# A change to a kernel

A Trainium2 kernel in raw Bass. Each change is traced through the code before it is run; then its result is given, and at the end why.

## The inputs

From the reference program:

~~~python
kernel_name = 'mk_seq_postln_d1_jaxref_r2_29f903'
_drawn_inputs = setup_inputs
def setup_inputs(seed: int=0):
    np.random.seed(seed)
    _w = jnp.asarray
    def _L0_attn_setup():
        import jax, jax.numpy as jnp
        import numpy as np
        B, S, D = (8, 2048, 512)
        H, DK, DV, L = (8, 64, 64, 128)
        key = jax.random.key(seed)
        ks = jax.random.split(key, 6)
        x = jax.random.normal(ks[0], (B, S, D), dtype=jnp.float32)
        sd = 1.0 / np.sqrt(D)
        Wq = jax.random.normal(ks[1], (D, H * DK), dtype=jnp.float32) * sd
        Wk = jax.random.normal(ks[2], (D, H * DK), dtype=jnp.float32) * sd
        Wv = jax.random.normal(ks[3], (D, H * DV), dtype=jnp.float32) * sd
        betas = jax.random.normal(ks[4], (1, H, 1, DV), dtype=jnp.float32)
        Wo = jax.random.normal(ks[5], (H * DV, D), dtype=jnp.float32) * (1.0 / np.sqrt(H * DV))
        return {'x': x, 'Wq': Wq, 'Wk': Wk, 'Wv': Wv, 'betas': betas, 'Wo': Wo}
    _L0_attn_in = _L0_attn_setup()
    def _L0_ffn_setup():
        import jax, jax.numpy as jnp
        import numpy as np
        EPS = 1e-05
        def _quantize(W):
            gamma = jnp.mean(jnp.abs(W))
            return jnp.clip(jnp.round(W / (gamma + EPS)), -1.0, 1.0)
        key = jax.random.key(seed)
        k_x, k_w1, k_b1, k_w2, k_b2 = jax.random.split(key, 5)
        n_embd = 512
        d_ff = 4 * n_embd
        B, S = (4, 2048)
        bound1 = 1.0 / np.sqrt(n_embd)
        bound2 = 1.0 / np.sqrt(d_ff)
        x = jax.random.normal(k_x, (B, S, n_embd), dtype=jnp.float32)
        W1 = jax.random.uniform(k_w1, (d_ff, n_embd), jnp.float32, -bound1, bound1)
        b1 = jax.random.uniform(k_b1, (d_ff,), jnp.float32, -bound1, bound1)
        W2 = jax.random.uniform(k_w2, (n_embd, d_ff), jnp.float32, -bound2, bound2)
        b2 = jax.random.uniform(k_b2, (n_embd,), jnp.float32, -bound2, bound2)
        return {'x': x, 'W1': W1, 'b1': b1, 'W2': W2, 'b2': b2}
    _L0_ffn_in = _L0_ffn_setup()
    _d = {'L0_attn_x': _L0_attn_in['x'], 'L0_attn_Wq': _L0_attn_in['Wq'], 'L0_attn_Wk': _L0_attn_in['Wk'], 'L0_attn_Wv': _L0_attn_in['Wv'], 'L0_attn_betas': _L0_attn_in['betas'], 'L0_attn_Wo': _L0_attn_in['Wo'], 'L0_ffn_W1': _L0_ffn_in['W1'], 'L0_ffn_b1': _L0_ffn_in['b1'], 'L0_ffn_W2': _L0_ffn_in['W2'], 'L0_ffn_b2': _L0_ffn_in['b2']}
    _x0 = _d['L0_attn_x']
    _d['L0_attn_x'] = jax.random.normal(jax.random.fold_in(jax.random.key(seed), 1), (8, 1024, 512), dtype=_x0.dtype)
    del _x0
    return _d
def setup_inputs(seed=0):
    import zlib
    import numpy as np
    out = dict(_drawn_inputs(seed))
    spreads = {}
    factors = {'L0_ffn_b1': 43.484, 'L0_ffn_b2': 64.0}
    for name, (base, spread) in spreads.items():
        noise = np.random.default_rng([zlib.crc32(name.encode()), seed]).standard_normal(out[name].shape)
        drawn = base * np.exp(spread * noise) if base else spread * noise
        out[name] = jnp.asarray(drawn.astype(out[name].dtype))
    for name, factor in factors.items():
        out[name] = (out[name] * factor).astype(out[name].dtype)
    return out
~~~

## The kernel

This version passes the check below. Parts that the changes do not touch are left out, as marked.

~~~python
from contextlib import ExitStack
import concourse.bass as bass
import concourse.mybir as mybir
ALU = mybir.AluOpType
ACT = mybir.ActivationFunctionType
F32 = mybir.dt.float32
F16 = mybir.dt.float16
BF16 = mybir.dt.bfloat16
U32 = mybir.dt.uint32
AX_X = mybir.AxisListType.X
AX_XY = mybir.AxisListType.XY
P = 128
EXPONENT = 0x7F800000
EPS = 1e-5
TG = 2
LIVE = 2
NX = 4
NH32 = 4
PIECES = 4
NBLOCKS = 32
SEMAPHORES = """
    ident half ident16 ones bload
    wmax wrow wchain wall wscale wsplit_hi wsplit thr_row thr_all thr_chain threshold wsum above below below_pool
    wturn wput bias_turn bias_col bias_max bias_row bias_cell bias_all hs_chain hscale gate_exp gate_chain gates
    amax amax_row amax_cell amax_all xscale sc0 sc1 sc2
# ... lines 26 to 32 stand in the diff
    B, S, D = x.shape
    H, DV = betas.shape[1], betas.shape[3]
    DK = Wq.shape[1] // H
    F = W1.shape[0]
    KT = D // P
    FT = F // P
    NPAIR = H * DK // P
    NSEG = S // P
    GT = TG * P
    NG = B // TG * NSEG
    DV1 = DV + 1
    assert DK == DV == 64 and D == 512 and H == 8 and B % (TG * LIVE) == 0 and S % P == 0
    ctx = ExitStack()
    with ctx:
        def sb(name, shape, dt=F32):
            return ctx.enter_context(nc.sbuf_tensor(name, shape, dt))
        sem = {n: ctx.enter_context(nc.semaphore("s_" + n)) for n in SEMAPHORES.split()}
        s_raw = [ctx.enter_context(nc.semaphore(f"s_raw{i}")) for i in range(8)]
# ... lines 51 to 56 stand in the diff
        w_hi = {n: sb(f"w{n}_hi", [P, KT, D], F16) for n in "kqvo"}
        w_lo = {n: sb(f"w{n}_lo", [P, KT, D], F16) for n in "kqvo"}
        w1t = sb("w1t", [P, KT, F], F16)
        w2t = sb("w2t", [P, FT, D], F16)
        arena = sb("arena", [P, 4, 2048], F32)
        ident32 = sb("ident32", [P, P])
        ident16 = sb("ident16", [P, P], F16)
        minus16 = sb("minus16", [P, P], F16)
# ... lines 65 to 73 left out
        rows = sb("rows", [P, NX, TG, D])
# ... lines 75 to 80 left out
        sq_t = sb("sq_t", [P, NPAIR, GT])
# ... lines 82 to 84 left out
        v_hi = sb("v_hi", [P, TG, D], F16)
        v_lo = sb("v_lo", [P, TG, D], F16)
        v1 = sb("v1", [P, TG, H, DV1])
        sk = sb("sk", [P, TG, H * DK])
        prob = sb("prob", [P, TG, H, P])
        pt_hi = sb("pt_hi", [P, TG, H, P], F16)
# ... lines 91 to 99 stand in the diff
        inv_sum = sb("inv_sum", [P, TG, H])
        dot_scale = sb("dot_scale", [P, TG, H])
        inv_den = sb("inv_den", [P, TG, H])
# ... lines 103 to 109 left out
        rstd = sb("rstd", [P, 2, TG])
        flat = arena[:].rearrange("p a b -> p (a b)")
# ... lines 112 to 121 stand in the diff
        W_AT = {n: i for i, n in enumerate("kqvo")}
        INV_W = {"k": 0, "q": 1, "v": 2, "o": 3}
# ... lines 124 to 131 left out
        (G_ALL, G_POW, G_INV, G_SCALE, G_Q, G_K, G_V, G_EXP, G_V11, G_RUN, G_AINV, G_ASCALE, G_WO) = range(13)
        def w(i):
            return ws[:, i:i + 1]
        def gcol(g, i):
            return gs[:, g, i:i + 1]
        W_ORDER = "kvqo"
        SUM_ORDER = [(1, 1), (1, 3), (1, 0), (1, 2), (2, 0), (2, 2), (2, 3), (2, 1)]
        def place(g):
            half, r = divmod(g, LIVE * NSEG)
            seg, live = divmod(r, LIVE)
            return half * LIVE * TG + live * TG, seg, live
        def by_t(g, t):
            return TG * g + t + 1
        def by_half(g, t, half):
            return 4 * g + 2 * t + half + 1
# ... lines 147 to 159 left out
        bank_of = {}
        block = ctx.enter_context(nc.Block())
        @block.tensor
        def _(pe):
            turn = [0]
            bank_free = {}
            def take(job):
                b = 2 + turn[0] % 4
                turn[0] += 1
                bank_of[job] = b
                if b in bank_free:
                    pe.wait_ge(*bank_free[b])
                return b
            def project_qk(g, n, j):
# ... lines 174 to 181 left out
                for c in range(2):
                    cols = slice((2 * j + c) * P, (2 * j + c + 1) * P)
# ... lines 184 to 202 left out
            def scores(g, t):
# ... lines 204 to 210 left out
                toks = slice(t * P, (t + 1) * P)
# ... lines 212 to 221 left out
            def turn_p(g, t, half):
# ... lines 223 to 230 left out
                bank_free[b] = (sem["pt"], by_half(g, t, half))
            def turn_sk(g, t):
                if g >= NG:
                    return
                b = take(("sk", g, t))
                pe.wait_ge(sem["elu"], 4 * g + 2)
                for c in range(NPAIR):
                    ins = pe.transpose(banks[b][:, c * P:(c + 1) * P], sk_t[:, c, t * P:(t + 1) * P], ident32[:])
                ins.then_inc(sem["skturn"], 1)
                bank_free[b] = (sem["skrow"], by_t(g, t))
            def read_memory(g, t):
# ... lines 242 to 260 stand in the diff
                b = take(("pv", g, t))
                ps = banks[b][:].rearrange("p (h v) -> p h v", h=H)
                pe.wait_ge(sem["pt"], by_half(g, t, 1))
                pe.wait_ge(sem["v"], by_t(g, t))
                for h in range(H):
                    cols = slice(h * DV, (h + 1) * DV)
                    at = h % 2 * NPAIR + h // 2
                    pe.matmul(ps[:, h], pt_hi[:, t, at], v_hi[:, t, cols], start=True, stop=False)
                    pe.matmul(ps[:, h], pt_hi[:, t, at], v_lo[:, t, cols], start=False, stop=False)
                    ins = pe.matmul(ps[:, h], pt_lo[:, t, at], v_hi[:, t, cols], start=False, stop=True)
                ins.then_inc(sem["pv"], 1)
                bank_free[b] = (sem["attd"], by_t(g, t))
# ... lines 273 to 323 stand in the diff
                n = 8 * g + j
                ps = banks[n % 2][:].rearrange("p (c t) -> p c t", c=2)
                if n < 2:
# ... lines 327 to 338 stand in the diff
                    return
                own = 6 + t
                toks = slice(t * P, (t + 1) * P)
                if piece == 0 and g:
                    pe.wait_ge(sem["res1"], by_t(g - 1, t))
                elif piece == 0:
# ... lines 345 to 389 left out
            def turn_w(n):
# ... lines 391 to 400 left out
                for j in range(4):
                    cols = slice(j * P, (j + 1) * P)
                    pe.matmul(ps[:, j], wabove[:, n % 2, cols], ident16[:], start=True, stop=False)
                    ins = pe.matmul(ps[:, j], wbelow[:, n % 2, cols], minus16[:], start=False, stop=True)
                ins.then_inc(sem["wturn"], 1)
# ... lines 406 to 437 left out
            turn_p(0, 1, 0)
# ... lines 439 to 445 stand in the diff
            turn_w(7)
# ... lines 447 to 456 left out
            for g in range(1, NG + 2):
                ffn_up(g - 2, 6)
# ... lines 459 to 465 stand in the diff
                    turn_w(20)
# ... lines 467 to 469 left out
                ffn_down(g - 2, 0, 1)
# ... lines 471 to 477 stand in the diff
                    turn_w(24)
# ... lines 479 to 491 left out
                ffn_down(g - 2, 1, 1)
# ... lines 493 to 499 stand in the diff
                ffn_down(g - 2, 1, 3)
# ... lines 501 to 510 left out
                turn_p(g, 1, 1)
# ... lines 512 to 518 stand in the diff
        def _(dve):
            def group_max(g):
                if g >= NG:
                    return
                dve.wait_ge(s_x[g % NX], 16 * (g // NX + 1))
                if g == 2:
                    dve.wait_ge(sem["amax_row"], 1)
                elif g > 2:
# ... lines 527 to 555 left out
            def scalars(g, level):
                if g >= NG:
                    return
                _, seg, _ = place(g)
# ... lines 560 to 586 left out
            def qk_split(g, n, j):
# ... lines 588 to 591 left out
                pairs = slice(2 * j, 2 * j + 2)
                count = 4 * g + 2 * (n == "q") + j + 1
                hi, lo = (q_hi, q_lo) if n == "q" else (k_hi, k_lo)
                dve.wait_ge(sem["kq_exp"], count)
                if g:
                    dve.wait_ge(sem["score"], by_t(g - 1, 1))
                dve.scalar_tensor_tensor(out=lo[:, pairs], in0=ps, scalar=2.0 ** -24, in1=hi[:, pairs], op0=ALU.mult,
                                         op1=ALU.subtract).then_inc(sem[n + "lo"], 1)
                if g:
                    if n == "q":
                        dve.wait_ge(sem["num"], by_half(g - 1, 1, 1))
                    else:
                        dve.wait_ge(sem["skturn"], by_t(g - 1, 1))
                dst = (sq_t if n == "q" else sk_t)[:, pairs].rearrange("p c t -> p (c t)")
                dve.scalar_tensor_tensor(out=dst, in0=exp_tmp[:], scalar=1.0, in1=relu_tmp[:], op0=ALU.min,
                                         op1=ALU.add).then_inc(sem["elu"], 1)
            def v_split(g, t):
                if g >= NG:
                    return
                dve.wait_ge(sem["v1"], by_t(g, t))
                if g:
                    dve.wait_ge(sem["pv"], by_t(g - 1, t))
                dve.scalar_tensor_tensor(out=v_lo[:, t], in0=banks[bank_of["v", g, t]][:], scalar=2.0 ** -24, in1=v_hi[:, t],
                                         op0=ALU.mult, op1=ALU.subtract).then_inc(sem["v"], 1)
            def score_max(g, t, half):
# ... lines 617 to 619 left out
                hs = slice(4 * half, 4 * half + 4)
# ... lines 621 to 629 left out
            def p_split(g, t, half):
# ... lines 631 to 633 left out
                hs = slice(4 * half, 4 * half + 4)
                dve.wait_ge(sem["pt_hi"], by_half(g, t, half))
                dve.scalar_tensor_tensor(out=pt_lo[:, t, hs], in0=ps, scalar=2.0 ** 13, in1=pt_hi[:, t, hs], op0=ALU.mult,
                                         op1=ALU.subtract).then_inc(sem["pt"], 1)
            def invert_sums(g, t):
                if g >= NG:
                    return
                dve.wait_ge(sem["pexp"], by_half(g, t, 1))
                dve.reciprocal(inv_sum[:, t], row_sum[:, t]).then_inc(sem["invsum"], 1)
            def scale_sums(g, t):
# ... lines 644 to 646 left out
                dve.tensor_scalar(dot_scale[:, t], inv_sum[:, t], gcol(g, G_V11), None, ALU.mult).then_inc(sem["mix"], 1)
# ... lines 648 to 664 stand in the diff
                    return
                ps = banks[bank_of["pv", g, t]][:].rearrange("p (h v) -> p h v", h=H)
                dve.wait_ge(sem["mix"], by_t(g, t))
                if g:
                    dve.wait_ge(sem["mixed"], by_t(g - 1, t))
                dve.wait_ge(sem["pv"], by_t(g, t))
                dve.tensor_tensor(att_dot[:, t], ps, dot_scale[:, t].unsqueeze(2).to_broadcast([P, H, DV]),
                                  ALU.mult).then_inc(sem["attd"], 1)
            def mem_add(g, t):
# ... lines 674 to 705 stand in the diff
                r = rows[:, g % NX, t]
                if which == 0:
                    dve.wait_ge(sem["wo"], by_t(g, t))
                    ins = dve.scalar_tensor_tensor(out=r, in0=banks[bank_of["wo", g, t]][:], scalar=gcol(g, G_WO), in1=r,
                                                   op0=ALU.mult, op1=ALU.add)
                else:
                    dve.wait_ge(sem["yb"], by_t(g, t))
# ... lines 713 to 720 left out
            def normalise(g, t, which):
                if not 0 <= g < NG:
                    return
                r = rows[:, g % NX, t]
# ... lines 725 to 738 stand in the diff
                n = 8 * g + j
# ... lines 740 to 745 left out
                if j % 2 == 0:
                    dve.wait_ge(sem["h_hi"], n + 1)
                    dve.tensor_tensor(lo, h32[:, n % NH32], hi, ALU.subtract).then_inc(sem["h_dve"], 1)
# ... lines 749 to 751 left out
            def w_chain(n):
                at = W_ORDER.index(n)
# ... lines 754 to 762 left out
            def w_scale(n):
                at = W_ORDER.index(n)
# ... lines 765 to 768 left out
            def w_split(n, j):
                cols = slice(j * D // 2, (j + 1) * D // 2)
# ... lines 771 to 789 left out
                    dve.wait_ge(sem["wturn"], n - 1)
# ... lines 791 to 885 left out
            p_split(0, 1, 0)
# ... lines 887 to 893 stand in the diff
            x_lo(1, 0)
# ... lines 895 to 908 left out
            for g in range(1, NG + 2):
                h_split(g - 2, 6)
                mem_add(g - 1, 1)
# ... lines 912 to 918 stand in the diff
                    compare(22)
# ... lines 920 to 922 left out
                qk_split(g, "q", 0)
# ... lines 924 to 930 stand in the diff
                    compare(25)
# ... lines 932 to 946 left out
                if g == 1:
# ... lines 948 to 954 stand in the diff
                x_scale(g + 1, 3)
# ... lines 956 to 960 left out
                if (g + 1) % (LIVE * NSEG) < LIVE and LIVE * NSEG <= g + 1 < NG:
                    reset_memory((g + 1) // (LIVE * NSEG), place(g + 1)[2])
# ... lines 963 to 974 left out
                h_split(g - 1, 3)
# ... lines 976 to 982 stand in the diff
                normalise(g, 0, 0)
        @block.scalar
        def _(act):
            def x_hi(g, t):
# ... lines 987 to 991 left out
                act.activation(x_split[:, t, 0:D], rows[:, g % NX, t], ACT.Copy, scale=gcol(g, G_SCALE)).then_inc(sem["x_hi"], 1)
            def qk_split(g, n, j):
# ... lines 994 to 998 left out
                count = 4 * g + 2 * (n == "q") + j + 1
                dst = q_hi if n == "q" else k_hi
# ... lines 1001 to 1004 left out
                scale = gcol(g, G_Q if n == "q" else G_K)
                if g == 0:
                    act.wait_ge(sem["sc1"], 1)
                if count > 1:
                    act.wait_ge(sem["elu"], count - 1)
                act.activation(exp_tmp[:], banks[b][:], ACT.Exp, scale=scale)
                act.activation(relu_tmp[:], banks[b][:], ACT.Relu, scale=scale).then_inc(sem["kq_exp"], 1)
            def v_split(g, t):
                if g >= NG:
                    return
                b = bank_of["v", g, t]
                if g:
                    act.wait_ge(sem["pv"], by_t(g - 1, t))
                    act.wait_ge(sem["upd"], by_half(g - 1, t, 1))
                else:
                    act.wait_ge(sem["ones"], 1)
                act.wait_ge(sem["vproj"], by_t(g, t))
                act.activation(v_hi[:, t], banks[b][:], ACT.Copy, scale=2.0 ** -24)
                act.activation(v1[:, t, :, 0:DV], banks[b][:].rearrange("p (h v) -> p h v", h=H), ACT.Copy,
                               scale=gcol(g, G_V)).then_inc(sem["v1"], 1)
            def exponentials(g, t, half):
                if g >= NG:
                    return
                ps = banks[bank_of["score", g, t, half]][:].rearrange("p (h t) -> p h t", h=4)
                if g:
                    act.wait_ge(sem["pturn"], by_half(g - 1, t, half))
                    act.wait_ge(sem["mix"], by_t(g - 1, t))
                act.wait_ge(sem["exp_bias"], by_half(g, t, half))
                for c in range(NPAIR):
                    at, h = NPAIR * half + c, 2 * c + half
# ... lines 1035 to 1037 left out
            def p_split(g, t, half):
                if g >= NG:
                    return
                ps = banks[bank_of["p", g, t, half]][:].rearrange("p (h t) -> p h t", h=4)
                if g:
                    act.wait_ge(sem["pv"], by_t(g - 1, t))
                act.wait_ge(sem["pturn"], by_half(g, t, half))
                act.activation(pt_hi[:, t, 4 * half:4 * half + 4], ps, ACT.Copy, scale=2.0 ** 13).then_inc(sem["pt_hi"], 1)
            def sk_copy(g, t):
                if g >= NG:
                    return
                if g:
# ... lines 1050 to 1074 stand in the diff
                n = 8 * g + j
                ps = banks[n % 2][:].rearrange("p (c t) -> p c t", c=2)
                if n == 0:
                    act.wait_ge(sem["hscale"], 1)
                    act.wait_ge(sem["wput"], NBLOCKS)
# ... lines 1080 to 1084 left out
                act.wait_ge(sem["ffn1"], n + 1)
# ... lines 1086 to 1090 left out
            def w_split(n, j):
                cols = slice(j * D // 2, (j + 1) * D // 2)
                act.wait_ge(sem["wscale"], W_ORDER.index(n) + 1)
                act.activation(w_hi[n][:, :, cols], raw[n][:, :, cols], ACT.Copy, scale=w(SCALE_W[n])).then_inc(sem["wsplit_hi"], 1)
            def w_sum(m, i):
                dst, src = unread, ffn_raw(m, i)
                if m == 2 and i >= 2:
                    dst, src = unread.rearrange("p (k f) -> p k f", k=KT), for_sum(i)
# ... lines 1099 to 1104 left out
            def put_w(n):
# ... lines 1106 to 1108 left out
                dst = w1t[:, :, f0:f0 + P] if m == 1 else w2t[:, b * 4:b * 4 + 4, i * P:(i + 1) * P]
                if n == 0:
                    act.wait_ge(sem["wsum"], 8)
                act.wait_ge(sem["wturn"], n + 1)
# ... lines 1113 to 1152 left out
            p_split(0, 1, 0)
# ... lines 1154 to 1160 stand in the diff
            for n in range(7, 12):
# ... lines 1162 to 1165 left out
            for g in range(1, NG + 2):
# ... lines 1167 to 1173 stand in the diff
                    put_w(21)
                qk_split(g, "q", 0)
# ... lines 1176 to 1182 stand in the diff
                    put_w(25)
# ... lines 1184 to 1193 left out
                if g == 1:
# ... lines 1195 to 1201 stand in the diff
                p_split(g, 0, 1)
# ... lines 1203 to 1207 left out
                p_split(g, 1, 1)
# ... lines 1209 to 1215 stand in the diff
        def _(pool):
            def fill_memory(half, live):
# ... lines 1218 to 1224 stand in the diff
                    return
                a = att_mem[:, t].rearrange("p h v -> p (h v)")
                b = att_dot[:, t].rearrange("p h v -> p (h v)")
                if first:
                    if g == 0 and t == 0:
                        pool.wait_ge(sem["gates"], 1)
                    pool.wait_ge(sem["attm"], by_half(g, t, 1))
                    pool.tensor_tensor(a, a, gate_in[:], ALU.mult).then_inc(sem["gated"], 1)
# ... lines 1233 to 1236 left out
                pool.tensor_tensor(a, a, b, ALU.add).then_inc(sem["mixed"], 1)
            def inverse_std(g, t, which):
                if not 0 <= g < NG:
                    return
                if g == 0 and t == 0 and which == 0:
                    pool.wait_ge(sem["half"], 2)
                pool.wait_ge(sem[f"mv{which}"], by_t(g, t))
                pool.tensor_scalar(var_eps[:, which, t:t + 1], mean_var[:, which, t, 1:2], EPS, None,
                                   ALU.add).then_inc(sem[f"var{which}"], 1)
# ... lines 1246 to 1248 left out
            def add_bias(g, t):
                if not 0 <= g < NG:
                    return
# ... lines 1252 to 1258 stand in the diff
                    return
# ... lines 1260 to 1263 left out
                pool.tensor_tensor(lo, h32[:, n % NH32], hi, ALU.subtract).then_inc(sem["h_pool"], 1)
# ... lines 1265 to 1271 left out
                    pool.wait_ge(sem["wturn"], n - 1)
                pool.tensor_scalar(wbelow[:, n % 2, :], src, w(BELOW[m]), None, ALU.is_lt).then_inc(sem["below_pool"], 1)
            pool.memset(ident32[:], 0.0).then_inc(sem["half"], 1)
            pool.wait_ge(sem["half"], 1)
            pool.affine_select(out=ident32[:], in_=ident32[:], compare_op=ALU.not_equal, fill=1.0, base=0, pattern=[[-1, P]],
                               channel_multiplier=1).then_inc(sem["ident"], 1)
            pool.memset(minus_half[:], -0.5).then_inc(sem["half"], 1)
# ... lines 1279 to 1323 left out
        def _(sp):
            def load_x(g):
                if g >= NG:
                    return
                b0, seg, _ = place(g)
# ... lines 1329 to 1340 left out
            def load_ffn_w(m, i):
                before = {(1, 2): "k", (1, 3): "q", (2, 0): "v", (2, 1): "o"}.get((m, i))
                if before:
                    sp.wait_ge(sem["wsplit"], 2 * W_ORDER.index(before) + 2)
                if m == 2 and i >= 2:
                    last = 4 * i + 3
                    sp.wait_ge(sem["above"], last + 1)
                    sp.wait_ge(sem["below"], last // 2 + 1)
                    sp.wait_ge(sem["below_pool"], last // 2 + 1)
                if m == 1:
                    src = W1.rearrange("(i f p) d -> i p f d", i=4, p=P)[i]
                    dst = ffn_raw(m, i).rearrange("p (f d) -> p f d", d=D)
                else:
# ... lines 1354 to 1364 stand in the diff
            def turn_x(g, t):
                if g >= NG:
                    return
                sp.wait_ge(sem["x_lo"], by_t(g, t))
# ... lines 1369 to 1374 stand in the diff
                b0, seg, _ = place(g)
                sp.wait_ge(sem["norm1"], by_t(g, t))
                sp.dma_start(out[b0 + t, seg * P:(seg + 1) * P, :], rows[:, g % NX, t]).then_inc(s_out[g % NX][t], 16)
# ... lines 1378 to 1380 left out
            sp.dma_start(gate_in[:], betas.rearrange("a h b v -> (a b) (h v)").rearrange("a n -> (a n)")
                         .partition_broadcast(P)).then_inc(sem["bload"], 16)
            sp.dma_start(b2_all[:], b2.partition_broadcast(P)).then_inc(sem["bload"], 16)
            sp.dma_start(b1_rows[:], b1.rearrange("(f p) -> f p", p=P)).then_inc(sem["bload"], 16)
# ... lines 1385 to 1392 left out
            load_x(2)
# ... lines 1394 to 1410 stand in the diff
                for t in range(TG):
                    sp.wait_ge(s_out[i][t], 16 * (NG // NX))
_INS = ["L0_attn_x", "L0_attn_Wq", "L0_attn_Wk", "L0_attn_Wv", "L0_attn_betas", "L0_attn_Wo",
        "L0_ffn_W1", "L0_ffn_b1", "L0_ffn_W2", "L0_ffn_b2"]
def kernel(**inputs):
# ... lines 1416 to 1420 left out
    for name in _INS:
        a = np.ascontiguousarray(inputs[name])
        arrays[f"in_{name}"] = a
        args.append(nc.dram_tensor(f"in_{name}", a.shape, mybir.dt.from_np(a.dtype), kind="ExternalInput").ap())
    shape = inputs["L0_attn_x"].shape
    args.append(nc.dram_tensor("out_rows", shape, F32, kind="ExternalOutput").ap())
# ... lines 1427 to 1429 left out
~~~

## The check

Each version is built for the chip and then run in the instruction-level simulator with its race detector on. The run must end, and the outputs must be finite and agree with the reference within bounds. A version can fail by a data race, a semaphore race, a deadlock, NaN or inf, wrong values, a read of memory that it has not written, or a refusal by the build. The simulator fills memory that was never written with NaN and refuses most reads of bytes that still belong to an earlier tile. The race detector takes semaphore waits and drains, with what follows from them, as order. Queue order serves between TensorE's matmuls and transposes, except in the row-tile case below; on another engine it does not order a compute instruction's write after an earlier compute instruction's read, whatever the distance. It also counts as data races, when nothing orders them, two engines on one PSUM bank and 32-partition quadrant, reads included; two matmuls from different row tiles of one tiling mode into one bank and quadrant; and two Pool instructions in which different Q7 cores both read or both write the same 16 partitions, the cores being counted from each operand's start partition. A wait on an engine's compute instruction covers its earlier compute instructions. Most reads of SBUF or PSUM bytes last written under another tensor's name are refused, padding included.

## Change 1, to the kernel above

~~~diff
--- before.py
+++ after.py
@@ -26,7 +26,7 @@
     x_hi x_lo kproj qproj kq_exp klo qlo elu vproj v_hi v1 v
     score rowmax exp_bias pexp pturn pt_hi pt skturn skrow
     reset_fill reset mem num den attm invsum mix pv attd gated mixed upd
-    aturn at_hi at wo res0 bn0 mv0 var0 rstd0 norm0 yturn yt_hi yt yb
+    a_hi a_lo wo res0 bn0 mv0 var0 rstd0 norm0 y_hi y_lo yb
     ffn1 relu h_hi h_dve h_pool ffn2 res1 bn1 mv1 var1 rstd1 norm1
 """
 def build_program(nc, x, Wq, Wk, Wv, betas, Wo, W1, b1, W2, b2, out):
@@ -51,6 +51,8 @@
         s_there = [ctx.enter_context(nc.semaphore(f"s_there{i}")) for i in range(2)]
         s_back = [ctx.enter_context(nc.semaphore(f"s_back{i}")) for i in range(2)]
         s_x = [ctx.enter_context(nc.semaphore(f"s_x{i}")) for i in range(NX)]
+        s_at = [ctx.enter_context(nc.semaphore(f"s_at{t}")) for t in range(TG)]
+        s_yt = [ctx.enter_context(nc.semaphore(f"s_yt{t}")) for t in range(TG)]
         s_xt = [ctx.enter_context(nc.semaphore(f"s_xt{t}")) for t in range(TG)]
         s_out = [[ctx.enter_context(nc.semaphore(f"s_out{i}_{t}")) for t in range(TG)] for i in range(NX)]
         banks = [ctx.enter_context(nc.psum_tensor(f"bank{i}", [P, 512], F32)) for i in range(8)]
@@ -91,9 +93,9 @@
         pt_lo = sb("pt_lo", [P, TG, H, P], F16)
         att_mem = sb("att_mem", [P, TG, H, DV])
         att_dot = sb("att_dot", [P, TG, H, DV])
-        at_hi = sb("at_hi", [P, TG, KT, P], F16)
-        at_lo = sb("at_lo", [P, TG, KT, P], F16)
-        mem = sb("mem", [P, LIVE * TG, NPAIR, 2 * DV1])
+        ay_split = sb("ay_split", [P, TG, 2 * D], F16)
+        at = sb("at", [P, TG, 2 * KT, P], F16)
+        mem = sb("mem", [P, LIVE * TG, NPAIR, DV1])
         row_max = sb("row_max", [P, TG, H])
         exp_bias = sb("exp_bias", [P, TG, H])
         row_sum = sb("row_sum", [P, TG, H])
@@ -112,10 +114,9 @@
         h_hi = flat[:, 0:2048].bitcast(F16).rearrange("p (f t) -> p f t", f=FT)
         h_lo = flat[:, 2048:4096].bitcast(F16).rearrange("p (f t) -> p f t", f=FT)
         h32 = flat[:, 4096:4096 + NH32 * 512].rearrange("p (b t) -> p b t", b=NH32)
-        yt_hi = sb("yt_hi", [P, 2, KT, GT], F16)
-        yt_lo = sb("yt_lo", [P, 2, KT, GT], F16)
-        wabove = yt_hi[:, 1].rearrange("p k t -> p (k t)").rearrange("p (b n) -> p b n", b=2)
-        wbelow = yt_lo[:, 1].rearrange("p k t -> p (k t)").rearrange("p (b n) -> p b n", b=2)
+        yt = sb("yt", [P, 2, TG, 2 * KT, P], F16)
+        wabove = yt[:, 1, 0].rearrange("p k t -> p (k t)").rearrange("p (b n) -> p b n", b=2)
+        wbelow = yt[:, 1, 1].rearrange("p k t -> p (k t)").rearrange("p (b n) -> p b n", b=2)
         unread = rows[:, NX - 1].rearrange("p t d -> p (t d)").bitcast(BF16)
         raw = {n: arena[:, i, :].rearrange("p (k n) -> p k n", k=KT) for i, n in enumerate("kqvo")}
         dram_w = {"k": Wk, "q": Wq, "v": Wv, "o": Wo}
@@ -242,19 +243,21 @@
                 if g >= NG:
                     return
                 _, seg, live = place(g)
-                for j in range(2):
-                    b = take(("read", g, t, j))
-                    ps = banks[b][:, 0:4 * DV1].rearrange("p (c n) -> p c n", c=2)
-                    pe.wait_ge(sem["elu"], 4 * g + 4)
-                    if seg:
-                        pe.wait_ge(sem["mem"], by_half(g - LIVE, t, 1))
-                    else:
-                        pe.wait_ge(sem["reset"], by_t(g // (LIVE * NSEG) * LIVE + live, t))
-                    for c in range(2):
-                        ins = pe.matmul(ps[:, c], sq_t[:, 2 * j + c, t * P:(t + 1) * P], mem[:, live * TG + t, 2 * j + c],
+                ps = []
+                for e in range(2):
+                    b = take(("read", g, t, e))
+                    ps.append(banks[b][:, 0:NPAIR * DV1].rearrange("p (c n) -> p c n", c=NPAIR))
+                    bank_free[b] = (sem["attm"], by_half(g, t, e))
+                pe.wait_ge(sem["elu"], 4 * g + 4)
+                if seg:
+                    pe.wait_ge(sem["mem"], by_t(g - LIVE, t))
+                else:
+                    pe.wait_ge(sem["reset"], by_t(g // (LIVE * NSEG) * LIVE + live, t))
+                for c in range(NPAIR):
+                    for e, own in enumerate((slice(0, DK), slice(DK, P))):
+                        ins = pe.matmul(ps[e][:, c], sq_t[own, c, t * P:(t + 1) * P], mem[own, live * TG + t, c],
                                         start=True, stop=True)
-                    ins.then_inc(sem["num"], 1)
-                    bank_free[b] = (sem["attm"], by_half(g, t, j))
+                ins.then_inc(sem["num"], 1)
             def attend(g, t):
                 if not 0 <= g < NG:
                     return
@@ -273,51 +276,29 @@
             def update_memory(g, t):
                 if not 0 <= g < NG:
                     return
-                vv = v1[:, t].rearrange("p (c e) n -> p c (e n)", e=2)
-                for j in range(2):
-                    b = take(("upd", g, t, j))
-                    ps = banks[b][:, 0:4 * DV1].rearrange("p (c n) -> p c n", c=2)
-                    pe.wait_ge(sem["skrow"], by_t(g, t))
-                    pe.wait_ge(sem["v1"], by_t(g, t))
-                    for c in range(2):
-                        ins = pe.matmul(ps[:, c], sk[:, t, (2 * j + c) * P:(2 * j + c + 1) * P], vv[:, 2 * j + c],
-                                        start=True, stop=True)
-                    ins.then_inc(sem["upd"], 1)
-                    bank_free[b] = (sem["mem"], by_half(g, t, j))
-            def turn_att(g, t):
-                if not 0 <= g < NG:
-                    return
-                b = take(("att", g, t))
-                ps = banks[b][:].rearrange("p (k c) -> p k c", k=KT)
-                a = att_mem[:, t].rearrange("p h v -> p (h v)")
-                pe.wait_ge(sem["mixed"], by_t(g, t))
-                for k in range(KT):
-                    ins = pe.transpose(ps[:, k], a[:, k * P:(k + 1) * P], ident32[:])
-                ins.then_inc(sem["aturn"], 1)
-                bank_free[b] = (sem["at"], by_t(g, t))
+                b = take(("upd", g, t))
+                ps = banks[b][:, 0:NPAIR * DV1].rearrange("p (c n) -> p c n", c=NPAIR)
+                pe.wait_ge(sem["skrow"], by_t(g, t))
+                pe.wait_ge(sem["v1"], by_t(g, t))
+                for c in range(NPAIR):
+                    for e, own in enumerate((slice(0, DK), slice(DK, P))):
+                        h = 2 * c + e
+                        ins = pe.matmul(ps[own, c], sk[:, t, h * DK:(h + 1) * DK], v1[:, t, h], start=True, stop=True)
+                ins.then_inc(sem["upd"], 1)
+                bank_free[b] = (sem["mem"], by_t(g, t))
             def project_out(g, t):
                 if not 0 <= g < NG:
                     return
                 b = take(("wo", g, t))
                 if g == 0 and t == 0:
                     pe.wait_ge(sem["wsplit"], 8)
-                pe.wait_ge(sem["at"], by_t(g, t))
+                pe.wait_ge(s_at[t], 16 * (g + 1))
                 for k in range(KT):
-                    pe.matmul(banks[b][:], at_hi[:, t, k], w_hi["o"][:, k, :], start=k == 0, stop=False)
-                    pe.matmul(banks[b][:], at_hi[:, t, k], w_lo["o"][:, k, :], start=False, stop=False)
-                    ins = pe.matmul(banks[b][:], at_lo[:, t, k], w_hi["o"][:, k, :], start=False, stop=k == KT - 1)
+                    pe.matmul(banks[b][:], at[:, t, k], w_hi["o"][:, k, :], start=k == 0, stop=False)
+                    pe.matmul(banks[b][:], at[:, t, k], w_lo["o"][:, k, :], start=False, stop=False)
+                    ins = pe.matmul(banks[b][:], at[:, t, KT + k], w_hi["o"][:, k, :], start=False, stop=k == KT - 1)
                 ins.then_inc(sem["wo"], 1)
                 bank_free[b] = (sem["res0"], by_t(g, t))
-            def turn_y(g, t):
-                if not 0 <= g < NG:
-                    return
-                b = take(("y", g, t))
-                ps = banks[b][:].rearrange("p (k c) -> p k c", k=KT)
-                pe.wait_ge(sem["norm0"], by_t(g, t))
-                for k in range(KT):
-                    ins = pe.transpose(ps[:, k], rows[:, g % NX, t, k * P:(k + 1) * P], ident32[:])
-                ins.then_inc(sem["yturn"], 1)
-                bank_free[b] = (sem["yt"], by_t(g, t))
             def ffn_up(g, j):
                 if not 0 <= g < NG:
                     return
@@ -327,12 +308,13 @@
                     pe.wait_ge(sem["wput"], NBLOCKS)
                 else:
                     pe.wait_ge(sem["relu"], n - 1)
-                pe.wait_ge(sem["yt"], by_t(g, 1))
+                for t in range(TG):
+                    pe.wait_ge(s_yt[t], 16 * (g + 1))
                 for c in range(2):
                     cols = slice((2 * j + c) * P, (2 * j + c + 1) * P)
                     for k in range(KT):
-                        pe.matmul(ps[:, c], w1t[:, k, cols], yt_hi[:, g % 2, k, :], start=k == 0, stop=False)
-                        ins = pe.matmul(ps[:, c], w1t[:, k, cols], yt_lo[:, g % 2, k, :], start=False, stop=k == KT - 1)
+                        pe.matmul(ps[:, c], w1t[:, k, cols], yt[:, g % 2, :, k], start=k == 0, stop=False)
+                        ins = pe.matmul(ps[:, c], w1t[:, k, cols], yt[:, g % 2, :, KT + k], start=False, stop=k == KT - 1)
                 ins.then_inc(sem["ffn1"], 1)
             def ffn_down(g, t, piece):
                 if not 0 <= g < NG:
@@ -439,7 +421,6 @@
             turn_w(3)
             turn_p(0, 1, 1)
             turn_w(4)
-            turn_att(0, 0)
             turn_w(5)
             update_memory(0, 0)
             turn_w(6)
@@ -459,7 +440,6 @@
                 update_memory(g - 1, 1)
                 project_qk(g, "k", 0)
                 ffn_up(g - 2, 7)
-                turn_y(g - 1, 0)
                 project_qk(g, "k", 1)
                 ffn_down(g - 2, 0, 0)
                 if g == 1:
@@ -471,7 +451,6 @@
                 if g == 1:
                     turn_w(22)
                     turn_w(23)
-                turn_att(g - 1, 1)
                 project_qk(g, "q", 1)
                 ffn_down(g - 2, 0, 2)
                 if g == 1:
@@ -493,7 +472,6 @@
                 if g == 1:
                     turn_w(30)
                     turn_w(31)
-                turn_y(g - 1, 1)
                 ffn_down(g - 2, 1, 2)
                 project_v(g, 1)
                 turn_p(g, 0, 0)
@@ -512,7 +490,6 @@
                 ffn_up(g - 1, 3)
                 update_memory(g, 0)
                 ffn_up(g - 1, 4)
-                turn_att(g, 0)
                 ffn_up(g - 1, 5)
                 project_out(g, 0)
         @block.vector
@@ -648,17 +625,17 @@
             def read_scale(g, t):
                 if g >= NG:
                     return
-                for j in range(2):
-                    ps = banks[bank_of["read", g, t, j]][:, 0:4 * DV1].rearrange("p (c n) -> p c n", c=2)
-                    heads = ps.rearrange("p c (e n) -> p (c e) n", e=2)
-                    hs = slice(4 * j, 4 * j + 4)
-                    dve.wait_ge(sem["num"], by_half(g, t, j))
-                    dve.reciprocal(inv_den[:, t, hs], heads[:, :, DV]).then_inc(sem["den"], 1)
-                    if g and j == 0:
-                        dve.wait_ge(sem["aturn"], by_t(g - 1, t))
-                    dve.wait_ge(sem["den"], by_half(g, t, j))
-                    dve.tensor_tensor(att_mem[:, t, hs], heads[:, :, 0:DV],
-                                      inv_den[:, t, hs].unsqueeze(2).to_broadcast([P, 4, DV]),
+                for e in range(2):
+                    ps = banks[bank_of["read", g, t, e]][:, 0:NPAIR * DV1].rearrange("p (c n) -> p c n", c=NPAIR)
+                    hs = slice(NPAIR * e, NPAIR * e + NPAIR)
+                    dst = att_mem[:, t].rearrange("p (c e) v -> p e c v", e=2)[:, e]
+                    if e == 0:
+                        dve.wait_ge(sem["num"], by_t(g, t))
+                    dve.reciprocal(inv_den[:, t, hs], ps[:, :, DV]).then_inc(sem["den"], 1)
+                    if g and e == 0:
+                        dve.wait_ge(sem["a_lo"], by_t(g - 1, t))
+                    dve.wait_ge(sem["den"], by_half(g, t, e))
+                    dve.tensor_tensor(dst, ps[:, :, 0:DV], inv_den[:, t, hs].unsqueeze(2).to_broadcast([P, NPAIR, DV]),
                                       ALU.mult).then_inc(sem["attm"], 1)
             def att_scale(g, t):
                 if not 0 <= g < NG:
@@ -674,32 +651,26 @@
                 if not 0 <= g < NG:
                     return
                 _, seg, live = place(g)
-                for j in range(2):
-                    ps = banks[bank_of["upd", g, t, j]][:, 0:4 * DV1].rearrange("p (c n) -> p c n", c=2)
-                    if j == 0:
-                        if seg:
-                            dve.wait_ge(sem["mem"], by_half(g - LIVE, t, 1))
-                        else:
-                            dve.wait_ge(sem["reset"], by_t(g // (LIVE * NSEG) * LIVE + live, t))
-                    dve.wait_ge(sem["upd"], by_half(g, t, j))
-                    for rs, cs in ((slice(0, DK), slice(0, DV1)), (slice(DK, P), slice(DV1, 2 * DV1))):
-                        m = mem[rs, live * TG + t, 2 * j:2 * j + 2, cs]
-                        ins = dve.tensor_tensor(m, ps[rs, :, cs], m, ALU.add)
-                    ins.then_inc(sem["mem"], 1)
+                m = mem[:, live * TG + t]
+                if seg:
+                    dve.wait_ge(sem["mem"], by_t(g - LIVE, t))
+                else:
+                    dve.wait_ge(sem["reset"], by_t(g // (LIVE * NSEG) * LIVE + live, t))
+                dve.wait_ge(sem["num"], by_t(g, t))
+                dve.wait_ge(sem["upd"], by_t(g, t))
+                dve.tensor_tensor(m, banks[bank_of["upd", g, t]][:, 0:NPAIR * DV1].rearrange("p (c n) -> p c n", c=NPAIR), m,
+                                  ALU.add).then_inc(sem["mem"], 1)
             def reset_memory(half, live):
                 for t in range(TG):
-                    count = by_t(half * LIVE + live, t)
-                    m = mem[:, live * TG + t]
-                    dve.wait_ge(sem["reset_fill"], count)
-                    dve.memset(m[0:DK, :, DV:DV1], 1.0 / DK)
-                    dve.memset(m[DK:P, :, 2 * DV1 - 1:2 * DV1], 1.0 / DK).then_inc(sem["reset"], 1)
-            def at_split(g, t):
-                if not 0 <= g < NG:
-                    return
-                ps = banks[bank_of["att", g, t]][:].rearrange("p (k c) -> p k c", k=KT)
-                dve.wait_ge(sem["at_hi"], by_t(g, t))
-                dve.scalar_tensor_tensor(out=at_lo[:, t], in0=ps, scalar=gcol(g, G_ASCALE), in1=at_hi[:, t], op0=ALU.mult,
-                                         op1=ALU.subtract).then_inc(sem["at"], 1)
+                    dve.wait_ge(sem["reset_fill"], by_t(half * LIVE + live, t))
+                    dve.memset(mem[:, live * TG + t, :, DV:DV1], 1.0 / DK).then_inc(sem["reset"], 1)
+            def a_lo(g, t):
+                if not 0 <= g < NG:
+                    return
+                dve.wait_ge(sem["a_hi"], by_t(g, t))
+                dve.scalar_tensor_tensor(out=ay_split[:, t, D:2 * D], in0=att_mem[:, t].rearrange("p h v -> p (h v)"),
+                                         scalar=gcol(g, G_ASCALE), in1=ay_split[:, t, 0:D], op0=ALU.mult,
+                                         op1=ALU.subtract).then_inc(sem["a_lo"], 1)
             def residual(g, t, which):
                 if not 0 <= g < NG:
                     return
@@ -725,14 +696,12 @@
                 dve.wait_ge(sem[f"rstd{which}"], by_t(g, t))
                 dve.tensor_scalar(r, r, mean_var[:, which, t, 0:1], rstd[:, which, t:t + 1], ALU.subtract,
                                   ALU.mult).then_inc(sem[f"norm{which}"], 1)
-            def y_split(g, t):
-                if not 0 <= g < NG:
-                    return
-                ps = banks[bank_of["y", g, t]][:].rearrange("p (k c) -> p k c", k=KT)
-                toks = slice(t * P, (t + 1) * P)
-                dve.wait_ge(sem["yt_hi"], by_t(g, t))
-                dve.scalar_tensor_tensor(out=yt_lo[:, g % 2, :, toks], in0=ps, scalar=2.0 ** 9, in1=yt_hi[:, g % 2, :, toks],
-                                         op0=ALU.mult, op1=ALU.subtract).then_inc(sem["yt"], 1)
+            def y_lo(g, t):
+                if not 0 <= g < NG:
+                    return
+                dve.wait_ge(sem["y_hi"], by_t(g, t))
+                dve.scalar_tensor_tensor(out=ay_split[:, t, D:2 * D], in0=rows[:, g % NX, t], scalar=2.0 ** 9,
+                                         in1=ay_split[:, t, 0:D], op0=ALU.mult, op1=ALU.subtract).then_inc(sem["y_lo"], 1)
             def h_split(g, j):
                 if not 0 <= g < NG:
                     return
@@ -887,7 +856,7 @@
             compare(4)
             p_split(0, 1, 1)
             compare(5)
-            at_split(0, 0)
+            a_lo(0, 0)
             mem_add(0, 0)
             compare(6)
             compare(7)
@@ -912,7 +881,7 @@
                 group_max(g + 1)
                 qk_split(g, "k", 0)
                 h_split(g - 2, 7)
-                y_split(g - 1, 0)
+                y_lo(g - 1, 0)
                 qk_split(g, "k", 1)
                 if g == 1:
                     compare(21)
@@ -924,7 +893,7 @@
                 if g == 1:
                     compare(23)
                     compare(24)
-                at_split(g - 1, 1)
+                a_lo(g - 1, 1)
                 x_scale(g + 1, 1)
                 qk_split(g, "q", 1)
                 if g == 1:
@@ -948,7 +917,7 @@
                     compare(31)
                 x_scale(g + 1, 2)
                 score_max(g, 1, 1)
-                y_split(g - 1, 1)
+                y_lo(g - 1, 1)
                 v_split(g, 1)
                 invert_sums(g, 0)
                 p_split(g, 0, 0)
@@ -976,7 +945,7 @@
                 mem_add(g, 0)
                 scalars(g + 1, 2)
                 h_split(g - 1, 4)
-                at_split(g, 0)
+                a_lo(g, 0)
                 x_lo(g + 1, 1)
                 h_split(g - 1, 5)
                 residual(g, 0, 0)
@@ -1050,25 +1019,21 @@
                     act.wait_ge(sem["upd"], by_half(g - 1, t, 1))
                 act.wait_ge(sem["skturn"], by_t(g, t))
                 act.activation(sk[:, t], banks[bank_of["sk", g, t]][:], ACT.Copy).then_inc(sem["skrow"], 1)
-            def at_split(g, t):
-                if not 0 <= g < NG:
-                    return
-                ps = banks[bank_of["att", g, t]][:].rearrange("p (k c) -> p k c", k=KT)
+            def a_hi(g, t):
+                if not 0 <= g < NG:
+                    return
                 act.wait_ge(sem["sc2"], g + 1)
                 if g:
-                    act.wait_ge(sem["wo"], by_t(g - 1, t))
-                act.wait_ge(sem["aturn"], by_t(g, t))
-                act.activation(at_hi[:, t], ps, ACT.Copy, scale=gcol(g, G_ASCALE)).then_inc(sem["at_hi"], 1)
-            def y_split(g, t):
-                if not 0 <= g < NG:
-                    return
-                ps = banks[bank_of["y", g, t]][:].rearrange("p (k c) -> p k c", k=KT)
-                if g >= 2:
-                    act.wait_ge(sem["ffn1"], 8 * (g - 2) + 8)
-                elif g == 1:
-                    act.wait_ge(sem["wturn"], NBLOCKS)
-                act.wait_ge(sem["yturn"], by_t(g, t))
-                act.activation(yt_hi[:, g % 2, :, t * P:(t + 1) * P], ps, ACT.Copy, scale=2.0 ** 9).then_inc(sem["yt_hi"], 1)
+                    act.wait_ge(s_yt[t], 16 * g)
+                act.wait_ge(sem["mixed"], by_t(g, t))
+                act.activation(ay_split[:, t, 0:D], att_mem[:, t].rearrange("p h v -> p (h v)"), ACT.Copy,
+                               scale=gcol(g, G_ASCALE)).then_inc(sem["a_hi"], 1)
+            def y_hi(g, t):
+                if not 0 <= g < NG:
+                    return
+                act.wait_ge(s_at[t], 16 * (g + 1))
+                act.wait_ge(sem["norm0"], by_t(g, t))
+                act.activation(ay_split[:, t, 0:D], rows[:, g % NX, t], ACT.Copy, scale=2.0 ** 9).then_inc(sem["y_hi"], 1)
             def h_relu(g, j):
                 if not 0 <= g < NG:
                     return
@@ -1154,7 +1119,7 @@
             put_w(3)
             p_split(0, 1, 1)
             put_w(4)
-            at_split(0, 0)
+            a_hi(0, 0)
             put_w(5)
             put_w(6)
             x_hi(1, 0)
@@ -1167,7 +1132,7 @@
                 h_relu(g - 2, 6)
                 qk_split(g, "k", 0)
                 h_relu(g - 2, 7)
-                y_split(g - 1, 0)
+                y_hi(g - 1, 0)
                 qk_split(g, "k", 1)
                 if g == 1:
                     put_w(20)
@@ -1176,7 +1141,7 @@
                 if g == 1:
                     put_w(22)
                     put_w(23)
-                at_split(g - 1, 1)
+                a_hi(g - 1, 1)
                 qk_split(g, "q", 1)
                 if g == 1:
                     put_w(24)
@@ -1195,7 +1160,7 @@
                     put_w(30)
                     put_w(31)
                 exponentials(g, 1, 1)
-                y_split(g - 1, 1)
+                y_hi(g - 1, 1)
                 v_split(g, 1)
                 p_split(g, 0, 0)
                 sk_copy(g, 0)
@@ -1209,7 +1174,7 @@
                 x_hi(g + 1, 0)
                 h_relu(g - 1, 3)
                 h_relu(g - 1, 4)
-                at_split(g, 0)
+                a_hi(g, 0)
                 x_hi(g + 1, 1)
                 h_relu(g - 1, 5)
         @block.gpsimd
@@ -1218,7 +1183,7 @@
                 for t in range(TG):
                     if half:
                         last = half * LIVE * NSEG - LIVE + live
-                        pool.wait_ge(sem["mem"], by_half(last, t, 1))
+                        pool.wait_ge(sem["mem"], by_t(last, t))
                     pool.memset(mem[:, live * TG + t], 0.0).then_inc(sem["reset_fill"], 1)
             def gate_mix(g, t, first):
                 if not 0 <= g < NG:
@@ -1252,7 +1217,7 @@
                 r = rows[:, g % NX, t]
                 if g == 0 and t == 0:
                     pool.wait_ge(sem["bload"], 48)
-                pool.wait_ge(sem["yturn"], by_t(g, t))
+                pool.wait_ge(sem["y_lo"], by_t(g, t))
                 pool.tensor_tensor(r, r, b2_all[:], ALU.add).then_inc(sem["yb"], 1)
             def h_rest(g, j):
                 if not 0 <= g < NG:
@@ -1354,11 +1319,14 @@
                     src = W2.rearrange("(i p) f -> i p f", p=P)[i]
                     dst = ffn_raw(m, i)
                 sp.dma_start(dst, src).then_inc(ffn_raw_loaded(m, i)[0], 16)
-            def bounce(g):
+            def bounce_out(g):
                 if g >= NG:
                     return
                 sp.wait_ge(sem["amax"], g + 1)
                 sp.dma_start(amax_dram[g], amax[:, g % 2]).then_inc(s_there[g % 2], 16)
+            def bounce_back(g):
+                if g >= NG:
+                    return
                 sp.wait_ge(s_there[g % 2], 16 * ((g + 1) // 2))
                 sp.wait_ge(sem["amax_all"], g)
                 sp.dma_start(amax_row[:], amax_dram[g].partition_broadcast(P)).then_inc(s_back[g % 2], 16)
@@ -1369,6 +1337,22 @@
                 if g:
                     sp.wait_ge(sem["vproj"], by_t(g - 1, t))
                 sp.dma_start_transpose(xt[:, t], x_split[:, t]).then_inc(s_xt[t], 16)
+            def turn_att(g, t):
+                if not 0 <= g < NG:
+                    return
+                sp.wait_ge(sem["a_lo"], by_t(g, t))
+                if g:
+                    sp.wait_ge(sem["wo"], by_t(g - 1, t))
+                sp.dma_start_transpose(at[:, t], ay_split[:, t]).then_inc(s_at[t], 16)
+            def turn_y(g, t):
+                if not 0 <= g < NG:
+                    return
+                if g >= 2:
+                    sp.wait_ge(sem["ffn1"], 8 * (g - 2) + 8)
+                elif g == 1:
+                    sp.wait_ge(sem["wturn"], NBLOCKS)
+                sp.wait_ge(sem["y_lo"], by_t(g, t))
+                sp.dma_start_transpose(yt[:, g % 2, t], ay_split[:, t]).then_inc(s_yt[t], 16)
             def put_out(g, t):
                 if not 0 <= g < NG:
                     return
@@ -1394,17 +1378,24 @@
             load_ffn_w(1, 2)
             load_ffn_w(2, 0)
             load_ffn_w(1, 3)
-            bounce(1)
+            bounce_out(1)
+            bounce_back(1)
             load_ffn_w(2, 1)
+            turn_att(0, 0)
+            turn_x(1, 0)
             load_ffn_w(2, 2)
+            turn_x(1, 1)
             load_ffn_w(2, 3)
-            turn_x(1, 0)
-            turn_x(1, 1)
             for g in range(1, NG + 2):
-                bounce(g + 1)
+                turn_y(g - 1, 0)
+                bounce_out(g + 1)
+                bounce_back(g + 1)
+                turn_att(g - 1, 1)
                 put_out(g - 2, 0)
+                turn_y(g - 1, 1)
                 put_out(g - 2, 1)
                 turn_x(g + 1, 0)
+                turn_att(g, 0)
                 turn_x(g + 1, 1)
                 load_x(g + 2)
             for i in range(NX):
~~~

### Trace

1. The diff in order, without judgement.
 - Semaphore list: `aturn at_hi at` becomes `a_hi a_lo`, and `yturn yt_hi yt` becomes `y_hi y_lo`. DMA semaphores `s_at[t]` and `s_yt[t]` are new.
 - Buffers: `at_hi/at_lo` become `ay_split` and `at`. `mem` narrows from `2 * DV1` to `DV1`. `yt_hi/yt_lo` become `yt`, with `wabove/wbelow` as views of it.
 - PE `read_memory`: two banks, one per head parity, 64-row operands, and one increment of `num` per (g, t).
 - PE `update_memory`: one bank, 64-partition outputs, and one increment of `upd` per (g, t).
 - PE `turn_att` and `turn_y` are removed. `project_out` waits on `s_at`, and `ffn_up` waits on `s_yt`.
 - DVE: `read_scale`, `mem_add`, `reset_memory`, `a_lo` and `y_lo` are rewritten.
 - ACT: `a_hi` and `y_hi` replace the PSUM splits.
 - Pool: `fill_memory` waits `mem` at `by_t`, and `add_bias` waits `y_lo`.
 - SP: `bounce` is split in two, and DMA transposes for attention and y are added to the order.

2. Space. The old `at_hi` + `at_lo` took 2 x 2 x 4 x 128 x 2 = 4096 bytes per partition, and `at` takes 2 x 8 x 128 x 2 = 4096. `yt` takes 8192, the same as the two it replaces. `ay_split` adds 4096. `mem` falls from 4 x 4 x 130 x 4 = 8320 to 4160. The net change is -64 bytes, so space closes.

3. `read_memory` operands. `sq_t[own, c, ...]` and `mem[own, ...]` both start at partition 0 or both at 64, giving row tiles of 64. Could two row tiles write one bank and quadrant? The output is `ps[e]`, and `take` advances `b = 2 + turn[0] % 4`, so consecutive takes give different banks. Each parity keeps its own bank. The two takes wait on earlier owners before any matmul. This closes.

4. `update_memory` writes `ps[own, c]`, partitions 0-63 and 64-127 of one bank, with K = 128 for both. By the Trainium skill's PSUM page, `first_mm` clears bits only in the quadrants that the matmul writes. Every matmul is a complete group, on its own columns or its own partition half, so nothing accumulates across a clear. The head index `h = 2 * c + e` matches the partition half that `mem` is read with. `mem_add` covers all 128 partitions, and `reset_memory` sets column DV for both halves after the fill. The values close.

5. `ay_split` turnover for one t. `a_hi(0,t)` waits `mixed`. `a_lo` waits `a_hi` and writes the upper half. `turn_att` waits `a_lo`. `y_hi` waits `s_at[t] >= 16*(g+1)` before overwriting, and `y_lo` follows `y_hi`. `turn_y` waits `y_lo`, and `a_hi(1,t)` waits `s_yt[t] >= 16`. Each DMA has a semaphore per t, and the next transpose on that semaphore is issued only after the previous one has landed, so counts do not mix. `att_mem` is overwritten only after `a_lo(g-1,t)`, which itself follows `a_hi`. `rows` gets its bias only after `y_lo`. These close. All the transposes are issued from SP, one stream, with a 2-byte dtype and an SBUF destination, as the DMA page requires.

6. Semaphore totals, since two producers changed their rate. `by_t(g,t) = 2g + t + 1` and `by_half(g,t,half) = 4g + 2t + half + 1`. Earlier, `num` rose once per j, four per g. Now `ins.then_inc(sem["num"], 1)` stands after the loop, so `num` reaches 2g + t + 1 after `read_memory(g,t)`. `upd` changes in the same way, and `mem` is incremented once per (g,t). Which waits still use the old scale?
 - `mem`: `read_memory`, `mem_add`, `fill_memory` and the `bank_free` entry of `update_memory` all move to `by_t`. Closed.
 - `num`: `read_scale` and `mem_add` use `by_t`. The DVE `qk_split` still has `dve.wait_ge(sem["num"], by_half(g - 1, 1, 1))`. No hunk lies between the one that ends at the header of the vector block and the one in `read_scale`, so the line stands as printed.
 - `upd`: the ACT `v_split` and `sk_copy` still have `act.wait_ge(sem["upd"], by_half(g - 1, t, 1))`. In `sk_copy` the line is even visible as context.

7. Is the `num` wait merely later than needed, or can it never be met? Take g = 1, n = "q", j = 0. The threshold is `by_half(0,1,1)` = 0 + 2 + 1 + 1 = 4. After `read_memory(0,0)` and `read_memory(0,1)`, `num` = 2. It reaches 4 only after `read_memory(1,1)`.
 - `read_memory(1,t)` has `pe.wait_ge(sem["elu"], 4 * g + 4)` = 8 before its matmuls.
 - `elu` is incremented by the last instruction of the DVE `qk_split`, once per (n, j): 4 after g = 0, then k0 gives 5, k1 gives 6, q0 gives 7 and q1 gives 8.
 - The q0 increment is on the instruction that stands behind the `num >= 4` wait on the same DVE queue. `elu` therefore stays at 6.
 PE needs 8 before it can raise `num` past 2, and DVE needs `num` = 4 before it can raise `elu` past 6. That is a closed cycle, independent of timing. ACT also stops: `qk_split(1,"q",1)` has count 4 + 2 + 1 + 1 = 8 and waits `elu >= 7`.

8. The `upd` waits make a second cycle. `v_split(1,1)` on ACT waits `upd >= by_half(0,1,1)` = 4. That needs `update_memory(1,1)`, which waits `v1 >= by_t(1,1)` = 4, raised by `v_split(1,1)` itself. At t = 0 the threshold is 2, which is met. In a middle trip, g = 8, t = 0, the threshold would be 30 while only 16 increments come from g = 0..7. At the last group, the excess is larger still. This second cycle stands behind the one in step 7.

9. Could a fault show earlier, in the prologue or the first part of g = 1? In g = 0 the affected waits are under `if g:` and are skipped. `turn_y(0,0)` writes `yt[:, 0]`, while `wabove/wbelow` lie in `yt[:, 1]`, so it does not disturb them. `wabove` is `yt[:, 1, 0]`, 1024 elements, reshaped to 2 x 512, which is legal. `ffn_up` passes `yt[:, g % 2, :, k]`, [P, 2, 128], against a 256-column output: the element counts agree. In the SP prologue, `turn_att(0,0)` now stands before the last loads, and the lines that place those loads against PE and ACT are partly left out. A block there would also be a hang. No earlier race is seen in the printed lines.

10. Weighing. The stale `by_half` threshold on `num` in the DVE `qk_split` is met first and is certain on every schedule. The stale `upd` thresholds on ACT would block next. The transposes, banks and space close. The forecast is a deadlock in trip g = 1, with DVE at `num >= 4`, PE at `elu >= 8` and ACT at `elu >= 7`.

Verdict before the run: it deadlocks (chance of passing: 3 in 100).

### Result

The version deadlocked.

~~~text
DeadlockException: Deadlock detected!
simulate(): machine quiescent with 9 timeline(s) still parked — deadlock:
  Core 0: DVE waits for PE, PE waits for DVE.
  Core 0: DVE is stuck at I-19676 (TensorScalarPtr, kernel.py:583): s_num (Sem165) is 2 and must be >= 4. PE I-1045 (Matmult, kernel.py:258) would add 1, but comes 243 instructions after I-769, where PE is stuck; 61 more instructions would add to it.
  Core 0: PE is stuck at I-769 (EventSemaphore, just before kernel.py:385): s_above (Sem117) is 23 and must be >= 24. DVE I-19678 (TensorScalarPtr, kernel.py:760) would add 1, but comes 1 instruction after I-19676, where DVE is stuck; 8 more instructions would add to it.
  Core 0: SP is stuck at I-31322 (DmaTransposeAnt, kernel.py:1346): s_a_lo (Sem176) is 1 and must be >= 2. DVE I-19684 (TensorScalarPtr, kernel.py:671) would add 1, but comes 5 instructions after I-19676, where DVE is stuck; 62 more instructions would add to it.
  Core 0: ACT is stuck at I-25790 (Activation, kernel.py:1078): s_wturn (Sem120) is 23 and must be >= 24. PE I-777 (Matmult, kernel.py:386) would add 1, but comes 8 instructions after I-769, where PE is stuck; 8 more instructions would add to it.
  Core 0: PL is stuck at I-29985 (TensorScalarPtr, kernel.py:1238): s_wturn (Sem120) is 23 and must be >= 24. PE I-777 (Matmult, kernel.py:386) would add 1, but comes 8 
~~~

## Trying a fix

Steps 6 and 7 found it: DVE's `s_num` is 2 and must be >= 4, the stale `by_half` in `qk_split`. PE (`s_above` 23, needs 24) stops before step 7's `elu` wait. The repair is `by_t` there and in both stale `upd` waits of step 8.

~~~diff
--- before.py
+++ after.py
@@ -577,5 +577,5 @@
                 if g:
                     if n == "q":
-                        dve.wait_ge(sem["num"], by_half(g - 1, 1, 1))
+                        dve.wait_ge(sem["num"], by_t(g - 1, 1))
                     else:
                         dve.wait_ge(sem["skturn"], by_t(g - 1, 1))
@@ -985,5 +985,5 @@
                 if g:
                     act.wait_ge(sem["pv"], by_t(g - 1, t))
-                    act.wait_ge(sem["upd"], by_half(g - 1, t, 1))
+                    act.wait_ge(sem["upd"], by_t(g - 1, t))
                 else:
                     act.wait_ge(sem["ones"], 1)
@@ -1017,5 +1017,5 @@
                     return
                 if g:
-                    act.wait_ge(sem["upd"], by_half(g - 1, t, 1))
+                    act.wait_ge(sem["upd"], by_t(g - 1, t))
                 act.wait_ge(sem["skturn"], by_t(g, t))
                 act.activation(sk[:, t], banks[bank_of["sk", g, t]][:], ACT.Copy).then_inc(sem["skrow"], 1)
~~~

At g = 1 the `num` threshold becomes 2, already reached, and it still covers both reads of `sq_t`. The `upd` thresholds become 1 and 2, both raised by group 0, and still protect `v1` and `sk`. Space is unchanged. The remaining risk is a fault hidden behind the deadlock: the changed bank rotation or the order of SP transposes, since some placing lines are left out. The printed order suggests that both close. Chance of passing: 83 in 100.

The patched version passed the check.

The pass confirms that the three thresholds together let the program end with agreeing values and no race reported; a chip was not tried. The patch cures the fault and gives up nothing of the change: each wait still covers both tokens or its own token of the previous group. The two `upd` hunks were not tested alone. No further stale threshold shows in the printed lines.

## Why change 1 failed

A threshold must count the increments that actually exist; here `ins.then_inc(sem["num"], 1)` in `read_memory` sets the rate. Before the change, two increments per (g, t) made `by_half` exact for `num`, and likewise for `upd`. The cycle holds on every schedule, so a chip would hang too; the Trainium skill's page on debugging hangs lists unsatisfiable semaphore waits as a usual cause.

The trace in hindsight. The forecast of a deadlock was right, and steps 6 and 7 decided it.

Step 7's "ACT also stops: `qk_split(1,"q",1)`" is false: ACT parks earlier, at a `wturn` wait, in `put_w(23)`. Step 10's "PE at `elu >= 8` and ACT at `elu >= 7`" is false likewise: PE parks at an `above` wait, likely that of `turn_w(23)`, whose opening lines are left out. The `elu` cycle itself is real, but lies behind these. Step 6's "two producers changed their rate" is one short: `mem_add` also went from two increments of `mem` per (g, t) to one, as the step itself goes on to list.

The second cycle in step 8 holds by its counts, but no run met it: the patched version mends both `upd` waits together with the `num` wait.

Step 9 left the SP prologue open; the message settles it, since SP reached `turn_att(0,1)` in trip 1.

To carry over. When a change alters how often a semaphore is incremented, list every wait on that semaphore on every engine, unedited functions included, and recompute each threshold against the new count, for later trips as well as the first on which it is active: the `upd` wait of `v_split` at t = 0 is met at g = 1 and not at g = 2.
